# Selective state-space scan, mixture-of-experts layer and gated feed-forward layer

A Trainium2 kernel in raw Bass, and a series of changes to it. Each change is traced through the code, then its result is given.

The kernel walks the tokens in chunks, and five engines each follow a task order in which every task names how many chunks ahead or behind it works. ACT turns the projections into the softplus terms of `delta`, the decays and the rows of B and C; PE spreads one row of B over all partitions through PSUM; the Vector engine scans the states; Pool multiplies them by C, and PE sums the products. Later tasks route tokens to experts through row buffers in DRAM, apply layer norms and run the gated feed-forward. Many buffers have two or three slots, and `x_abs` and `dinv` reuse `zb` and `sp`. Counting semaphores alone order the engines, with wait values computed from the chunk number and step.

## The inputs

The reference program's inputs, by name, type and shape:

~~~text
L0_attn_x: float32 [8, 1024, 128]
L0_attn_A_log: float32 [128, 16]
L0_attn_D_param: float32 [128]
L0_attn_Wd: float32 [128, 128]
L0_attn_bd: float32 [128]
L0_attn_WB: float32 [128, 16]
L0_attn_bB: float32 [16]
L0_attn_WC: float32 [128, 16]
L0_attn_bC: float32 [16]
L0_attn_Wr: float32 [128, 4]
L0_attn_br: float32 [4]
L0_attn_up_w: float32 [4, 128, 512]
L0_attn_up_b: float32 [4, 512]
L0_attn_down_w: float32 [4, 512, 128]
L0_attn_down_b: float32 [4, 128]
L0_attn_ln_w: float32 [128]
L0_attn_ln_b: float32 [128]
L0_ffn_w_gate: int32 [384, 128]
L0_ffn_w_up: int32 [384, 128]
L0_ffn_w_down: int32 [128, 384]
~~~

## The kernel

This version passes the check below. Parts that the changes do not touch are left out, as marked.

~~~python
from contextlib import ExitStack
import numpy as np
import concourse.bass as bass
from concourse import mybir
F32 = mybir.dt.float32
F32R = mybir.dt.float32r
BF16 = mybir.dt.bfloat16
I32 = mybir.dt.int32
U32 = mybir.dt.uint32
ALU = mybir.AluOpType
ACT = mybir.ActivationFunctionType
X = mybir.AxisListType.X
NB, L, D = 8, 1024, 128
S = 16
E, F = 4, 512
NF = F // 128
H = 384
NH = H // 128
HALF = 512
NJ = HALF // 128
EPS = 1e-5
INV127 = 1.0 / 127.0
CLIP_B, CLIP_H = 2.0, 100.0
SAFE_B, SAFE_H = 1.98, 90.0
NDECAY, NSTATE, NPROD, NC, NW = 6, 3, 3, 3, 3
ROWS = 128
MAX_BLOCKS = L // ROWS + E - 1
W_DOWN, W_UPB = F, 2 * F
W_COLS = 2 * F + NF
WARM = 26
EXP_LN = "natural_log_exp_and_others"
FIRST, LATE = 8, 9
SETUP = 21
# ... lines 34 to 51 left out
CHUNKS = []
# ... lines 53 to 55 left out
NCH = len(CHUNKS)
PE_ORDER = [
# ... lines 58 to 77 left out
ACT_ORDER = [
    (-2, "silu", 7), (-3, "gate", 1, 2), (-2, "result", 7), (-2, "silu", 8), (-2, "result", 8), (-2, "silu", 9),
    (-2, "silu", 10), (-2, "result", 9), (0, "decay", 0), (-2, "result", 10), (-3, "norm", 1, 2), (0, "decay", 1),
    (-1, "y_copy"), (0, "decay", 2), (-1, "yT_copy"), (0, "decay", 3), (0, "decay", 4), (1, "z_copy"), (1, "bc_copy"),
    (0, "decay", 5), (1, "softplus"), (0, "decay", 6), (0, "decay", 7), (-2, "norm", 0, 1), (-2, "x_high", 0),
    (0, "decay", 8), (-2, "x_low", 0), (0, "decay", 9), (-2, "gate", 0, 0), (-2, "gate", 0, 1), (-2, "gate", 0, 2),
    (-1, "router_exp"), (0, "decay", 10), (0, "decay", 11), (-1, "sort_copy", 0), (0, "decay", 12), (-1, "silu", 0),
    (1, "bc_mid"), (-1, "silu", 1), (-1, "result", 0), (-1, "silu", 2), (-1, "sort_copy", 1), (-1, "result", 1),
    (-1, "sort_copy", 2), (1, "widen"), (1, "x_scaled"), (-1, "silu", 3), (-1, "result", 2), (0, "decay", 13),
    (0, "decay", 14), (-2, "norm", 1, 1), (0, "decay", 15), (-1, "result", 3), (-1, "silu", 4), (-2, "norm", 0, 2),
    (-1, "silu", 5), (-1, "result", 4), (-2, "x_high", 1), (-1, "silu", 6), (-2, "x_low", 1), (-1, "result", 5),
    (-2, "gate", 1, 0), (-2, "gate", 1, 1), (-1, "result", 6),
]
DVE_ORDER = [
    (0, "scan", 8), (0, "scan_rest", 8), (-2, "ff_mul", 0, 0), (-2, "ff_mul", 0, 1), (1, "b_max"), (0, "scan", 9), (0, "scan_rest", 9), (-2, "ff_mul", 0, 2),
    (0, "scan", 10), (0, "scan_rest", 10), (1, "bc_low"), (-2, "affine", 1), (-2, "stats", 1, 1), (-2, "aggr", 1, 1), (0, "scan", 11), (0, "scan_rest", 11), (1, "bound", 0),
    (-2, "stats", 0, 2), (-2, "aggr", 0, 2), (0, "scan", 12), (0, "scan_rest", 12), (0, "scan", 13), (0, "scan_rest", 13), (1, "dx"), (1, "bound", 1), (1, "over"),
    (-2, "ff_mul", 1, 0), (-2, "ff_mul", 1, 1), (-1, "router_pick"), (-2, "ff_mul", 1, 2), (0, "scan", 14), (0, "scan_rest", 14),
    (1, "flag"), (-2, "stats", 1, 2), (-2, "aggr", 1, 2), (0, "scan", 15), (0, "scan_rest", 15), (1, "scan", 0), (1, "scan_rest", 0), (1, "scan", 1), (1, "scan_rest", 1), (1, "scan", 2), (1, "scan_rest", 2),
    (0, "router_shift"), (1, "scan", 3), (1, "scan_rest", 3), (0, "slots"), (-1, "combine", 0), (1, "scan", 4), (1, "scan_rest", 4), (-1, "stats", 0, 0), (-1, "aggr", 0, 0),
    (1, "scan", 5), (1, "scan_rest", 5), (-1, "centre", 0), (1, "scan", 6), (1, "scan_rest", 6), (-1, "affine", 0), (-1, "stats", 0, 1), (-1, "aggr", 0, 1), (1, "scan", 7), (1, "scan_rest", 7),
    (-1, "combine", 1), (-1, "stats", 1, 0), (-1, "aggr", 1, 0), (-1, "centre", 1), (2, "delta"),
]
POOL_ORDER = [
    (-1, "prod", 12), (-1, "prod", 13), (-1, "prod", 14), (-3, "rstd", 1, 2), (-1, "prod", 15), (0, "prod", 0),
    (-2, "gather", 0), (-2, "gather", 1), (-2, "gather", 2), (0, "prod", 1), (-2, "gather", 3), (-2, "gather", 4),
    (0, "prod", 2), (-1, "scatter", 0), (0, "prod", 3), (-1, "scatter", 1), (0, "prod", 4), (-2, "x_shift", 1),
    (-2, "gather", 5), (-2, "gather", 6), (-2, "rstd", 0, 0), (-1, "scatter", 2), (-2, "gather", 7),
    (-1, "scatter", 3), (-2, "rstd", 0, 1), (-1, "scatter", 4), (0, "prod", 5), (-1, "scatter", 5),
    (-1, "scatter", 6), (-1, "scatter", 7), (-2, "rstd", 1, 0), (0, "prod", 6), (0, "prod", 7), (1, "bc_rest"),
    (0, "prod", 8), (0, "prod", 9), (1, "bound_input"), (-2, "rstd", 1, 1), (0, "prod", 10), (-1, "x_shift", 0),
    (-2, "rstd", 0, 2), (0, "prod", 11),
]
SP_ORDER = [
    (-2, "c", 4), (-3, "weights", 0), (-3, "weights", 1), (-3, "weights", 2), (-2, "c", 5), (-2, "c", 6),
    (-2, "c", 7), (-3, "rows"), (-2, "c", 8), (-2, "c", 9), (-2, "c", 10), (-3, "weights", 3), (-3, "x"),
    (-3, "weights", 4), (-3, "weights", 5), (-2, "c", 11), (-2, "c", 12), (-3, "weights", 6), (-2, "c", 13),
    (-3, "weights", 7), (-3, "weights", 8), (-2, "c", 14), (-3, "weights", 9), (-1, "over"), (-3, "store", 0),
    (-3, "weights", 10), (-2, "c", 15), (-1, "c", 0), (-1, "c", 1), (0, "xT"), (-3, "store", 1), (-3, "store", 2),
    (-1, "c", 2), (-1, "c", 3),
]
PE_FIRST = [
]
ACT_FIRST = [
]
DVE_FIRST = [
]
POOL_FIRST = [
]
SP_FIRST = [
]
PE_LAST = [
# ... lines 130 to 135 left out
ACT_LAST = [
    (-1, "silu", 7), (-2, "gate", 1, 2), (-1, "result", 7), (-1, "silu", 8), (-1, "result", 8), (-1, "silu", 9),
    (-1, "silu", 10), (-1, "result", 9), (-1, "result", 10), (-2, "norm", 1, 2), (-1, "norm", 0, 1),
    (-1, "x_high", 0), (-1, "x_low", 0), (-1, "gate", 0, 0), (-1, "gate", 0, 1), (-1, "gate", 0, 2),
    (-1, "norm", 1, 1), (-1, "x_high", 1), (-1, "x_low", 1), (-1, "gate", 1, 0), (-1, "gate", 1, 1),
    (-1, "gate", 1, 2), (-1, "norm", 0, 2), (-1, "norm", 1, 2),
]
DVE_LAST = [
    (-1, "affine", 1), (-1, "stats", 1, 1), (-1, "aggr", 1, 1), (-1, "ff_mul", 0, 0), (-1, "ff_mul", 0, 1), (-1, "ff_mul", 0, 2),
    (-1, "ff_mul", 1, 0), (-1, "ff_mul", 1, 1), (-1, "ff_mul", 1, 2), (-1, "stats", 0, 2), (-1, "aggr", 0, 2), (-1, "stats", 1, 2), (-1, "aggr", 1, 2),
]
POOL_LAST = [
    (-1, "x_shift", 1), (-2, "rstd", 1, 2), (-1, "gather", 0), (-1, "gather", 1), (-1, "gather", 2),
    (-1, "gather", 3), (-1, "gather", 4), (-1, "gather", 5), (-1, "rstd", 0, 0), (-1, "gather", 6), (-1, "gather", 7),
    (-1, "rstd", 0, 1), (-1, "rstd", 1, 0), (-1, "rstd", 1, 1), (-1, "rstd", 0, 2), (-1, "rstd", 1, 2),
]
SP_LAST = [
# ... lines 153 to 161 left out
def ff_bank(c, h):
    return "T" if c.n == NCH - 1 and h == 1 else "D"
# ... lines 164 to 196 left out
def iterations():
    ahead = [t[0] for order in (PE_ORDER, ACT_ORDER, DVE_ORDER, POOL_ORDER, SP_ORDER) for t in order]
    return range(-max(ahead), NCH - min(ahead))
def tasks(first, order, last):
    own = {tuple(t) for t in first} | {(NCH + k, *task) for k, *task in last}
    for n, *task in first:
        yield (CHUNKS[n], *task)
    for i in iterations():
        for ahead, *task in order:
            if 0 <= i + ahead < NCH and exists(CHUNKS[i + ahead], task) and (i + ahead, *task) not in own:
                yield (CHUNKS[i + ahead], *task)
    for k, *task in last:
        yield (CHUNKS[NCH + k], *task)
def count_fills():
    number, so_far = {}, {}
    for c, *task in tasks(PE_FIRST, PE_ORDER, PE_LAST):
        if task[0] not in ("spread", "skip", "add", "ff_part", "warm"):
            for b in banks_of(c, task):
                so_far[b] = so_far.get(b, 0) + 1
                number[b, c.n, tuple(task)] = so_far[b]
    return number
FILLS = count_fills()
def fills(bank, c, task):
    return FILLS[bank, c.n, tuple(task)]
def ssm_moe_ffn_kernel(nc, xT, x, a_log, d_param, wd, bd, wbc, bbc, wr, br, w_pack, biases, aux,
                       ln_w, ln_b, wg, wu, wdn, ident_c, sel_c, rev_c, out):
    ctx = ExitStack()
    with ctx:
        def sb(name, shape, dt=F32):
            return ctx.enter_context(nc.sbuf_tensor(name, shape, dt))
        def pb(name, shape, dt=F32):
            return ctx.enter_context(nc.psum_tensor(name, shape, dt))
        def sem(name):
            return ctx.enter_context(nc.semaphore(name))
# ... lines 231 to 244 left out
        lnb_sb = sb("lnb_sb", [128, D])
        ident = sb("ident", [128, D])
        identb = sb("identb", [128, 128], BF16)
        minus_ident = sb("minus_ident", [128, 128], F32R)
        ident127 = sb("ident127", [128, 128])
        selcol = sb("selcol", [128, S])
        sel = sb("sel", [128, S, 128], BF16)
        aux_sb = sb("aux_sb", [128, 129 + L // ROWS + MAX_BLOCKS])
        bias3 = sb("bias3", [96, D], BF16)
        of_block = sb("of_block", [96, 2, MAX_BLOCKS], BF16)
        lower = sb("lower", [128, 128], BF16)
        onesb = sb("onesb", [128, 128], BF16)
        ones_col = sb("ones_col", [128, 1])
        minus_half = sb("minus_half", [128, NJ])
        minus_one = sb("minus_one", [128, NJ])
        eps = sb("eps", [128, 2, NJ])
        limits = sb("limits", [128, 4])
        xT_sb = sb("xT_sb", [D, 2, L])
        zb = sb("zb", [D, L])
        sp = sb("sp", [D, L])
        bcf = sb("bcf", [128, L])
        parts = sb("parts", [128, 2, L], BF16)
        bmax = sb("bmax", [128, 2 * NJ], BF16)
        delta = sb("delta", [D, 2, L])
        dx = sb("dx", [D, 2, L])
        dinv = sp
        x_abs = zb
        bnd = sb("bnd", [D, L])
# ... lines 273 to 317 left out
        c_rows = nc.dram_tensor("c_rows", (2, S, L), F32, kind="Internal").ap()
        rows_in = nc.dram_tensor("rows_in", (MAX_BLOCKS * ROWS, D), F32, kind="Internal").ap()
        rows_out = nc.dram_tensor("rows_out", (MAX_BLOCKS * ROWS, D), F32, kind="Internal").ap()
# ... lines 321 to 332 left out
        late_ready = sem("late_ready")
        xT_in = [sem(f"xT_in{k}") for k in range(2)]
        xt_in = sem("xt_in")
        out_done = [sem(f"out_done{h}") for h in range(2)]
        parts_high = sem("parts_high")
        rest_ready = sem("rest_ready")
        parts_mid = sem("parts_mid")
        parts_ready = sem("parts_ready")
        c_stored = sem("c_stored")
        softplus_steps = sem("softplus_steps")
        delta_ready = sem("delta_ready")
        dx_ready = sem("dx_ready")
        x_abs_ready = sem("x_abs_ready")
# ... lines 346 to 388 left out
        def wait(eng, s, value):
            if value > 0:
                eng.wait_ge(s, value)
        def tokens(t, c, h):
            return t[:, h * HALF:h * HALF + c.hw]
        block = ctx.enter_context(nc.Block())
        @block.sync
        def _(sp_):
            def load_c(c, s):
                g = S * c.n + s
                if s == 0:
                    sp_.wait_ge(c_stored, 16 * (c.n + 1))
                wait(sp_, prod_ready, g - NC + 1)
                sp_.dma_start(c_wide[:, g % NC, 0:c.w], c_rows[c.n % 2, s:s + 1, 0:c.w].to_broadcast([D, c.w])
                              ).then_inc(c_in[g % NC], 16)
            def run(c, name, *args):
                n = c.n
                if name == "c":
                    load_c(c, *args)
                if name == "x":
                    for h in range(2):
                        wait(sp_, affined[h], c.with_half[h])
                    sp_.dma_start(xt[:, 0:c.tiles, :], x[c.b, c.t0:c.t0 + c.w, :].rearrange("(j p) d -> p j d", p=ROWS)
                                  ).then_inc(xt_in, 16)
                if name == "xT" and n > 0:
                    wait(sp_, state_ready, S * (c.n - 1))
                    wait(sp_, x_abs_ready, c.n - 1)
                    wait(sp_, skip_summed, c.n - 1)
                    wait(sp_, dx_ready, c.n - 1)
                    sp_.dma_start(xT_sb[:, c.n % 2, 0:c.w], xT[c.b][:, c.t0:c.t0 + c.w]).then_inc(xT_in[c.n % 2], 16)
                if name == "over":
                    sp_.wait_ge(flag_steps, 2 * n + 1)
                    sp_.dma_start(over_row[:, :], over[:, :]).then_inc(over_in, 16)
                if name == "weights":
                    (k,) = args
                    q = c.blocks0 + k
                    if k == 0:
                        sp_.wait_ge(blocks_ready, 2 * c.n + 1)
                    wait(sp_, result_ready, q - NW + 1)
                    e = sp_.value_load(block_expert[0:1, c.n % 2, k:k + 1], min_val=0, max_val=E - 1)
                    sp_.dma_start(weights[:, q % NW, :], w_pack[bass.ds(e, 1), :, :].rearrange("o p w -> p (o w)")
                                  ).then_inc(weights_in[q % NW], 16)
                if name == "rows":
                    sp_.wait_ge(scattered, 16 * (c.tiles0 + c.tiles))
                    wait(sp_, turned, c.groups0)
                    for g, (k0, k1) in enumerate(c.groups):
                        sp_.dma_start(y_sorted[:, k0:k1, :], rows_in.rearrange("(k p) d -> p k d", p=ROWS)[:, k0:k1, :]
                                      ).then_inc(sorted_in[g], 16)
                if name == "store":
                    (g,) = args
                    k0, k1 = c.groups[g]
                    sp_.wait_ge(result_ready, c.blocks0 + k1)
                    if g == 0:
                        wait(sp_, stored, 16 * c.groups0)
                        for h in range(2):
                            wait(sp_, gathered[h], 16 * NJ * c.with_half[h])
                    sp_.dma_start(rows_out.rearrange("(k p) d -> p k d", p=ROWS)[:, k0:k1, :], result[:, k0:k1, :]
                                  ).then_inc(stored, 16)
# ... lines 447 to 474 left out
            sp_.wait_ge(c_stored, 16 * NCH)
            sp_.wait_ge(stored, 16 * (CHUNKS[-1].groups0 + len(CHUNKS[-1].groups)))
            for h in range(2):
                sp_.wait_ge(out_done[h], 16 * (CHUNKS[-1].with_half[h] + (CHUNKS[-1].halves > h)))
        @block.tensor
        def _(pe):
            def spread_b(c, s, h):
                g = S * c.n + s
                p = c if s > 0 else CHUNKS[c.n - 1]
                if h == 0 and g > 0 and p.halves == 2:
                    pe.wait_ge(first_scanned, c.twos0 + s if s > 0 else p.twos0 + S)
                else:
                    wait(pe, state_ready, g)
                if s == 0:
                    pe.wait_ge(parts_ready, c.n + 1)
                    if c.n == 0:
                        pe.wait_ge(setup_dve, SETUP)
                pe.matmul(tokens(psB, c, h), sel[:, s, :], parts[:, c.n % 2, h * HALF:h * HALF + c.hw],
                          start=True, stop=True).then_inc(b_ready, 1)
            def add_turned(c, term, src, first, last, done):
                for j in range(c.tiles):
                    mm = pe.matmul(psY[:, j, :], src[:, j * ROWS:(j + 1) * ROWS], ident[:, :], is_transpose=True,
                                   start=(first and j % NJ == 0), stop=last, skip_group_check=True)
                mm.then_inc(done, 1)
            def add_skip(c):
                wait(pe, y_copied, c.n)
                pe.wait_ge(xT_in[c.n % 2], 16 * (c.n // 2 + 1))
                for j in range(c.tiles):
                    mm = pe.matmul(psY[:, j, :], xT_sb[:, c.n % 2, j * ROWS:(j + 1) * ROWS], diag[:, :],
                                   start=(j % NJ == 0), stop=False, skip_group_check=True)
                mm.then_inc(skip_summed, 1)
            def add_state(c, s):
                g = S * c.n + s
                pe.wait_ge(prod_ready, g + 1)
                add_turned(c, s, prod[:, g % NPROD, :], False, s == S - 1, summed)
            def add_ff(c, h, m):
                u, d = f"U{(m + NH) % 2}", ff_bank(c, h)
                pe.wait_ge(drained[u], fills(u, c, ("ff_up", h, m + NH)))
                for j in range(c.hj):
                    cols = slice(j * 128, (j + 1) * 128)
                    mm = pe.matmul(bank[d][:, cols], hh[:, m, cols], wdn_sb[:, m, :], start=False,
                                   stop=(m == NH - 1), skip_group_check=True)
                if m == NH - 1:
                    mm.then_inc(filled[d], 1)
            def keep_clock(c):
                pe.wait_ge(state_ready, S * (c.n + 1))
                pe.wait_ge(gathered[0], 16 * NJ * (c.with_half[0] + 1))
                for k in range(WARM):
                    pe.matmul(psB[:, 0:HALF], sel[:, 0, :], parts[:, c.n % 2, 0:HALF], start=True, stop=True)
            def fill(b, c, task):
                wait(pe, drained[b], fills(b, c, task) - 1)
            def run(c, name, *args):
                if name == "spread":
                    return spread_b(c, *args)
                if name == "skip":
# ... lines 530 to 539 left out
                if name in ("z", "bc"):
                    pe.wait_ge(xT_in[n % 2], 16 * (n // 2 + 1))
                    for h in range(c.halves):
                        fill(banks[h], c, task)
# ... lines 544 to 639 left out
                if name == "x_rest":
# ... lines 641 to 644 left out
                    pe.matmul(bank[d][:, 0:c.hw], minus_ident[:, :], x1h[:, 0:c.hw], start=False, stop=True,
                              skip_group_check=True).then_inc(filled[d], 1)
                if name == "ff_up":
                    h, k = args
# ... lines 649 to 668 left out
        def _(act):
            table = ["exp"]
            nc.scalar.preload_act_table_set(EXP_LN)
            def exp_table():
                if table[0] != "exp":
                    nc.scalar.preload_act_table_set(EXP_LN)
                    table[0] = "exp"
            act.wait_ge(first_in, 16 * FIRST)
            nc.scalar.activation(a_sb[:, :], a_sb[:, :], ACT.Exp).then_inc(setup_act, 1)
            act.wait_ge(setup_act, 1)
            nc.scalar.activation(a_sb[:, :], a_sb[:, :], ACT.Copy, scale=-1.0).then_inc(consts_ready, 1)
            act.wait_ge(consts_ready, 1)
            def run(c, name, *args):
                n = c.n
                w = slice(0, c.w)
                if name == "z_copy":
                    wait(act, flag_steps, 2 * n - 1)
                    for h, u in enumerate(("U0", "U1")[:c.halves]):
                        act.wait_ge(filled[u], fills(u, c, ("z",)))
                        nc.scalar.activation(tokens(zb, c, h), bank[u][:, 0:c.hw], ACT.Identity, bias=bd_sb[:, 0:1]
                                             ).then_inc(drained[u], 1)
                if name == "bc_copy":
                    wait(act, parts_ready, n)
                    wait(act, c_stored, 16 * n)
                    if n > 0:
                        act.wait_ge(drained["T"], fills("T", CHUNKS[n - 1], ("b_turn",)))
                    for h, u in enumerate(("U0", "U1")[:c.halves]):
                        act.wait_ge(filled[u], fills(u, c, ("bc",)))
                        nc.scalar.activation(tokens(bcf, c, h), bank[u][:, 0:c.hw], ACT.Identity, bias=bbc_sb[:, 0:1]
                                             ).then_inc(drained[u], 1)
                    wait(act, b_ready, S * CHUNKS[n - 1].halves0 if n > 0 else 0)
                    wait(act, prod_ready, S * (n - 1))
                    for u in ("U0", "U1")[:c.halves]:
                        act.wait_ge(drained[u], fills(u, c, ("bc",)))
                    nc.scalar.activation(parts[:, n % 2, w], bcf[:, w], ACT.Copy).then_inc(parts_high, 1)
                    act.dma_start(c_rows[n % 2, :, w], bcf[S:2 * S, w]).then_inc(c_stored, 16)
                if name == "bc_mid":
                    act.wait_ge(rest_ready, n + 1)
                    nc.scalar.activation(parts[64:128, n % 2, w], rest[64:128, w], ACT.Copy).then_inc(parts_mid, 1)
                if name == "softplus":
                    exp_table()
                    wait(act, flag_steps, 2 * n - 1)
                    for u in ("U0", "U1")[:c.halves]:
                        act.wait_ge(drained[u], fills(u, c, ("z",)))
                    nc.scalar.activation(sp[:, w], zb[:, w], ACT.Abs).then_inc(softplus_steps, 1)
                    act.wait_ge(softplus_steps, 3 * n + 1)
                    nc.scalar.activation(sp[:, w], sp[:, w], ACT.Exp, scale=-1.0).then_inc(softplus_steps, 1)
                    act.wait_ge(softplus_steps, 3 * n + 2)
                    nc.scalar.activation(sp[:, w], sp[:, w], ACT.Ln, bias=1.0).then_inc(softplus_steps, 1)
                if name == "x_scaled":
                    act.wait_ge(xT_in[n % 2], 16 * (n // 2 + 1))
                    act.wait_ge(delta_ready, n + 1)
                    nc.scalar.activation(x_abs[:, w], xT_sb[:, n % 2, w], ACT.Abs).then_inc(x_abs_ready, 1)
                if name == "widen":
                    act.wait_ge(delta_ready, n + 1)
                    nc.scalar.activation(dinv[:, w], delta[:, n % 2, w], ACT.Identity, bias=inv_alpha[:, 0:1]
                                         ).then_inc(dinv_ready, 1)
                if name == "decay":
                    (s,) = args
                    exp_table()
                    g = S * n + s
                    act.wait_ge(delta_ready, n + 1)
                    wait(act, state_ready, g - NDECAY + 1)
                    nc.scalar.activation(decay[:, g % NDECAY, w], delta[:, n % 2, w], ACT.Exp, scale=a_sb[:, s:s + 1]
                                         ).then_inc(decay_ready, 1)
                if name == "y_copy":
                    act.wait_ge(summed, S * (n + 1))
# ... lines 736 to 743 left out
                if name == "yT_copy":
                    if n > 0:
                        act.wait_ge(filled["T"], fills("T", CHUNKS[n - 1], ("logits",)))
                    for h, t in enumerate(banks_of(c, ("yT_turn",))):
                        act.wait_ge(filled[t], fills(t, c, ("yT_turn",)))
                        nc.scalar.activation(tokens(yT, c, h), bank[t][:, 0:c.hw], ACT.Copy).then_inc(drained[t], 1)
                        act.wait_ge(drained[t], fills(t, c, ("yT_turn",)))
                        act.sem_inc(yT_copied, 1)
# ... lines 752 to 837 left out
        def _(dve):
            v = nc.vector
            steps = [0]
            def setup(ins):
                steps[0] += 1
                ins.then_inc(setup_dve, 1)
                dve.wait_ge(setup_dve, steps[0])
# ... lines 845 to 858 left out
            setup(v.tensor_reduce(inv_alpha[:, :], a_sb[:, :], X, ALU.max))
            setup(v.tensor_scalar(inv_alpha[:, :], inv_alpha[:, :], -1.0, 1e-30, ALU.mult, ALU.max))
            setup(v.reciprocal(inv_alpha[:, :], inv_alpha[:, :]))
            v.memset(peak[:, :], 0.0).then_inc(consts_ready, 1)
            dve.wait_ge(consts_ready, 2)
            v.memset(first_block[:, 0:1], 0.0).then_inc(consts_ready, 1)
            setup(v.tensor_copy(sel[:, :, :], selcol[:, :].rearrange("p (s o) -> p s o", o=1).to_broadcast([128, S, 128])))
            setup(v.tensor_scalar(minus_ident[:, :], ident[:, :], -1.0, None, ALU.mult))
            setup(v.tensor_scalar(ident127[:, :], ident[:, :], 127.0, None, ALU.mult))
            dve.wait_ge(ff_in, 48)
            stage = prod[:, 0:2, :].rearrange("p n t -> p (n t)").bitcast(I32)
            setup(v.tensor_copy(wg_sb[:, :], stage[:, 0:H]))
            setup(v.tensor_copy(wu_sb[:, :], stage[:, H:2 * H]))
            setup(v.tensor_copy(wdn_sb[:, :, :].rearrange("p m d -> p (m d)"), stage[:, 2 * H:3 * H]))
            assert steps[0] == SETUP
            def wide(t, n, d, partitions=128):
                return t.rearrange("p (n o) -> p n o", o=1).to_broadcast([partitions, n, d])
            def again(t, n, d, partitions=128):
                return t.rearrange("p (o e) -> p o e", o=1).to_broadcast([partitions, n, d])
# ... lines 878 to 895 left out
            def slow_input(c):
                p = psB[:, 0:c.w]
                v.tensor_tensor(p, delta[:, c.n % 2, 0:c.w], p, ALU.mult).then_inc(slow_steps, 1)
                dve.wait_ge(slow_steps, 1)
                v.tensor_scalar(p, p, CLIP_B, -CLIP_B, ALU.min, ALU.max).then_inc(slow_steps, 1)
                dve.wait_ge(slow_steps, 2)
                dve.sem_clear(slow_steps)
                v.tensor_tensor(p, p, xT_sb[:, c.n % 2, 0:c.w], ALU.mult).then_inc(inp_ready, c.halves)
            def slow_scan(c, s):
                g = S * c.n + s
                a = decay[:, g % NDECAY, :]
                st = state[:, g % NSTATE, :]
                def step(now, before):
                    if before is None:
                        v.tensor_copy(st[:, now], psB[:, now]).then_inc(slow_steps, 1)
                    else:
                        v.scalar_tensor_tensor(out=st[:, now], in0=a[:, now], scalar=before,
                                               in1=psB[:, now], op0=ALU.mult, op1=ALU.add).then_inc(slow_steps, 1)
                    dve.wait_ge(slow_steps, 1)
                    v.tensor_scalar(st[:, now], st[:, now], CLIP_H, -CLIP_H, ALU.min, ALU.max
                                    ).then_inc(slow_steps, 1)
                    dve.wait_ge(slow_steps, 2)
                    dve.sem_clear(slow_steps)
# ... lines 919 to 924 left out
            def run(c, name, *args):
                n = c.n
                w = slice(0, c.w)
                if name == "b_max":
                    dve.wait_ge(filled["T"], fills("T", c, ("b_turn",)))
                    v.tensor_reduce(bmax[:, 0:c.tiles],
                                    bank["T"][:, 0:32 * c.tiles].rearrange("p (j s) -> p j s", s=32)[:, :, 0:S],
                                    X, ALU.max, apply_absolute_value=True).then_inc(drained["T"], 1)
                if name == "delta":
                    dve.wait_ge(softplus_steps, 3 * (n + 1))
                    wait(dve, decay_ready, S * (n - 1))
                    v.scalar_tensor_tensor(out=delta[:, n % 2, w], in0=zb[:, w], scalar=0.0, in1=sp[:, w],
                                           op0=ALU.max, op1=ALU.add).then_inc(delta_ready, 1)
                if name == "dx":
                    dve.wait_ge(xT_in[n % 2], 16 * (n // 2 + 1))
                    dve.wait_ge(delta_ready, n + 1)
                    v.tensor_tensor(dx[:, n % 2, w], delta[:, n % 2, w], xT_sb[:, n % 2, w], ALU.mult
                                    ).then_inc(dx_ready, 1)
                if name == "bc_low":
                    dve.wait_ge(parts_mid, n + 1)
                    v.tensor_tensor(parts[96:128, n % 2, w], rest[96:128, w], parts[96:128, n % 2, w], ALU.subtract
                                    ).then_inc(parts_ready, 1)
                if name == "bound":
                    (h,) = args
                    dve.wait_ge(delta_ready, n + 1)
                    dve.wait_ge(parts_ready, n + 1)
                    dve.wait_ge(filled["T"], fills("T", c, ("b_spread", h)))
                    dve.wait_ge(bnd_ready, n + 1)
# ... lines 953 to 956 left out
                    v.tensor_tensor_reduce(tokens(bnd, c, h), tokens(bnd, c, h), cols, 1.0, 0.0,
                                           ALU.mult, ALU.max, peak[:, 2 + h:3 + h]).then_inc(drained["T"], 1)
                if name == "over":
                    dve.wait_ge(drained["T"], fills("T", c, ("b_spread", c.halves - 1)))
                    v.tensor_tensor(over[:, :], peak[:, :], limits[:, :], ALU.is_gt).then_inc(flag_steps, 1)
                if name == "flag":
                    dve.wait_ge(over_in, 16 * (n + 1))
                    v.tensor_reduce(clip_flag[:, :], over_row[:, :], X, ALU.max).then_inc(flag_steps, 1)
                    dve.wait_ge(flag_steps, 2 * n + 2)
                if name == "router_shift":
# ... lines 967 to 975 left out
                    dve.wait_ge(drained["T"], fills("T", c, ("logits",)))
                    v.tensor_reduce(rsmall[:, 0, j], rs[:, j, :], X, ALU.max).then_inc(router_steps, 1)
                    dve.wait_ge(router_steps, 7 * n + 1)
                    v.tensor_tensor(rs[:, j, :], rs[:, j, :], wide(rsmall[:, 0, j], c.tiles, E), ALU.subtract
                                    ).then_inc(router_steps, 2)
                    dve.wait_ge(router_steps, 7 * n + 3)
                    v.scalar_tensor_tensor(out=rcode[:, j, :], in0=rs[:, j, :], scalar=0.0,
                                           in1=again(rev_sb[:, :], c.tiles, E),
                                           op0=ALU.is_equal, op1=ALU.mult).then_inc(router_steps, 1)
                    dve.wait_ge(router_steps, 7 * n + 4)
                    v.tensor_reduce(rsmall[:, 1, j], rcode[:, j, :], X, ALU.max).then_inc(router_steps, 1)
                    dve.wait_ge(router_steps, 7 * n + 5)
                    v.tensor_tensor(chosen[:, j, :], rcode[:, j, :], wide(rsmall[:, 1, j], c.tiles, E), ALU.is_equal
# ... lines 989 to 1130 left out
                if name == "scan_rest":
# ... lines 1132 to 1135 left out
                    with dve.Else():
                        dve.wait_ge(inp_ready, S * c.halves0 + s * c.halves + 2)
                        dve.wait_ge(first_scanned, c.twos0 + s + 1)
                        v.tensor_tensor_scan(state[:, g % NSTATE, HALF:c.w], decay[:, g % NDECAY, HALF:c.w],
# ... lines 1140 to 1143 left out
            def keep_state(c, s):
                g = S * c.n + s
                if c.n + 1 < NCH and CHUNKS[c.n + 1].follows:
                    dve.wait_ge(state_ready, g + 1)
                    v.tensor_copy(carry[:, s:s + 1], state[:, g % NSTATE, c.w - 1:c.w])
# ... lines 1149 to 1152 left out
        def _(pool):
            g_ = nc.gpsimd
            def run(c, name, *args):
                n = c.n
                w = slice(0, c.w)
                if name == "prod":
                    (s,) = args
                    g = S * n + s
                    if g == 0:
                        pool.wait_ge(setup_dve, SETUP)
                    pool.wait_ge(state_ready, g + 1)
                    pool.wait_ge(c_in[g % NC], 16 * (g // NC + 1))
                    wait(pool, summed, g - NPROD + 1)
                    g_.tensor_tensor(prod[:, g % NPROD, w], state[:, g % NSTATE, w], c_wide[:, g % NC, w], ALU.mult
                                     ).then_inc(prod_ready, 1)
                if name == "bc_rest":
                    pool.wait_ge(parts_high, n + 1)
                    wait(pool, flag_steps, 2 * n - 1)
                    g_.tensor_tensor(rest[:, w], bcf[:, w], parts[:, n % 2, w], ALU.subtract).then_inc(rest_ready, 1)
                if name == "bound_input":
                    pool.wait_ge(x_abs_ready, n + 1)
                    pool.wait_ge(dinv_ready, n + 1)
                    pool.wait_ge(parts_ready, n + 1)
                    g_.tensor_tensor(bnd[:, w], dinv[:, w], x_abs[:, w], ALU.mult).then_inc(bnd_ready, 1)
                if name == "scatter":
                    (j,) = args
                    if j == 0:
                        pool.wait_ge(zeroed, 32)
                        pool.wait_ge(slots_ready, n + 1)
                        pool.wait_ge(y_copied, n + 1)
                        for m in range(3):
                            wait(pool, sorted_in[m], 16 * c.with_group[m])
                        wait(pool, scattered, 16 * c.tiles0)
                    g_.indirect_dma_start(rows_in, bass.IndirectOffsetOnAxis(slot[:, n % 2, j:j + 1].bitcast(U32), 0),
                                          ytok[:, n % 2, j, :], None).then_inc(scattered, 16)
                if name == "gather":
                    (j,) = args
                    if j == 0:
                        pool.wait_ge(stored, 16 * (c.groups0 + len(c.groups)))
                    if j % NJ == 0:
                        wait(pool, mixed[j // NJ], c.with_half[j // NJ])
                    g_.indirect_dma_start(chosen_out[:, j, :], None, rows_out,
                                          bass.IndirectOffsetOnAxis(slot[:, n % 2, j:j + 1].bitcast(U32), 0)
                                          ).then_inc(gathered[j // NJ], 16)
                if name == "rstd":
                    h, k = args
                    turn = c.with_half[h]
                    hj = slice(0, c.hj)
                    pool.wait_ge(stats_steps[h], 3 * turn + k + 1)
                    wait(pool, normed[h], 2 * turn + max(k - 1, 0))
                    g_.tensor_tensor(ve[:, h, hj], mv[:, h, hj, 1], eps[:, int(k == 2), hj], ALU.add
                                     ).then_inc(rstd_steps, 1)
                    if k == 0:
                        pool.wait_ge(rstd_steps, 1)
                        pool.sem_clear(rstd_steps)
                        g_.tensor_tensor(rstd[:, h, hj], ve[:, h, hj], minus_half[:, hj], ALU.pow
                                         ).then_inc(rstd_ready[h], 1)
                        return
                    g_.tensor_tensor(minus_mean[:, h, hj], mv[:, h, hj, 0], minus_one[:, hj], ALU.mult
                                     ).then_inc(rstd_steps, 1)
                    pool.wait_ge(rstd_steps, 2)
                    g_.tensor_tensor(rstd[:, h, hj], ve[:, h, hj], minus_half[:, hj], ALU.pow).then_inc(rstd_steps, 1)
                    pool.wait_ge(rstd_steps, 3)
                    pool.sem_clear(rstd_steps)
                    g_.tensor_tensor(shift[:, h, hj], minus_mean[:, h, hj], rstd[:, h, hj], ALU.mult
                                     ).then_inc(rstd_ready[h], 1)
                if name == "x_shift":
                    (h,) = args
                    jj = slice(h * NJ, h * NJ + c.hj)
                    if n == 0 and h == 0:
                        pool.wait_ge(consts_in, 16 * LATE)
                    pool.wait_ge(xt_in, 16 * (n + 1))
                    lb = lnb_sb[:, :].rearrange("p (o d) -> p o d", o=1).to_broadcast([128, c.hj, D])
                    g_.tensor_tensor(xt[:, jj, :], xt[:, jj, :], lb, ALU.add).then_inc(shifted[h], 1)
            for t in tasks(POOL_FIRST, POOL_ORDER, POOL_LAST):
                run(*t)
def kernel(**inputs):
# ... lines 1230 to 1232 left out
    x = np.ascontiguousarray(a["attn_x"])
    wb, wc = a["attn_WB"], a["attn_WC"]
    none = np.zeros((D, 32), wb.dtype)
    pad = np.zeros(32, wb.dtype)
    bcb = np.concatenate([a["attn_bB"], a["attn_bC"]])
    sel = np.zeros((128, S), np.float32)
    for row in (0, 64, 96):
        sel[row:row + S] = np.eye(S, dtype=np.float32)
    up_w, down_w = a["attn_up_w"], a["attn_down_w"]
    w_pack = np.concatenate([
        up_w, down_w.reshape(E, NF, 128, D).transpose(0, 2, 1, 3).reshape(E, 128, NF * D),
        a["attn_up_b"].reshape(E, NF, 128).transpose(0, 2, 1),
    ], axis=2)
# ... lines 1246 to 1248 left out
        np.broadcast_to(np.arange(MAX_BLOCKS, dtype=np.float32), (128, MAX_BLOCKS)),
        np.where(np.arange(128) % 32 < E, np.arange(128) % 32, -1).astype(np.float32).reshape(128, 1),
    ], axis=1)
    arrays = {
        "xT": x.transpose(0, 2, 1), "x": x, "a_log": a["attn_A_log"], "d_param": a["attn_D_param"].reshape(D, 1),
        "wd": a["attn_Wd"], "bd": a["attn_bd"].reshape(D, 1),
        "wbc": np.concatenate([wb, wc, none, wb, wc, wb, wc], axis=1),
        "bbc": np.concatenate([bcb, pad, bcb, bcb]).reshape(128, 1),
        "wr": a["attn_Wr"], "br": a["attn_br"].reshape(1, E), "w_pack": w_pack,
        "biases": a["attn_down_b"], "aux": aux,
        "ln_w": a["attn_ln_w"].reshape(1, D),
        "ln_b": a["attn_ln_b"].reshape(1, D), "wg": a["ffn_w_gate"].T, "wu": a["ffn_w_up"].T,
        "wdn": a["ffn_w_down"].T, "ident": np.eye(128, dtype=np.float32), "sel": sel,
        "rev": np.arange(E, 0, -1, dtype=np.float32).reshape(1, E),
# ... lines 1263 to 1265 left out
    for name, v in arrays.items():
        v = np.ascontiguousarray(v)
        feed[f"in_{name}"] = v
        args.append(nc.dram_tensor(f"in_{name}", v.shape, mybir.dt.from_np(v.dtype), kind="ExternalInput").ap())
    out = nc.dram_tensor("out", (NB, L, D), F32, kind="ExternalOutput").ap()
# ... lines 1271 to 1274 left out
~~~

## The check

Each version is built for the chip and then run in the instruction-level simulator with its race detector on. The run must end, and the outputs must be finite and agree with the reference within bounds. A version can fail by a data race (a PSUM bank conflict among them), a semaphore race, a deadlock, NaN or inf, wrong values, a read of memory that it has not written, or a refusal by the build. The simulator fills memory that was never written with NaN and refuses most reads of bytes that still belong to an earlier tile.

## Change 1, to the kernel above

~~~diff
--- before.py
+++ after.py
@@ -90,7 +90,7 @@
 ]
 DVE_ORDER = [
     (0, "scan", 8), (0, "scan_rest", 8), (-2, "ff_mul", 0, 0), (-2, "ff_mul", 0, 1), (1, "b_max"), (0, "scan", 9), (0, "scan_rest", 9), (-2, "ff_mul", 0, 2),
-    (0, "scan", 10), (0, "scan_rest", 10), (1, "bc_low"), (-2, "affine", 1), (-2, "stats", 1, 1), (-2, "aggr", 1, 1), (0, "scan", 11), (0, "scan_rest", 11), (1, "bound", 0),
+    (0, "scan", 10), (0, "scan_rest", 10), (-2, "affine", 1), (-2, "stats", 1, 1), (-2, "aggr", 1, 1), (0, "scan", 11), (0, "scan_rest", 11), (1, "bound", 0),
     (-2, "stats", 0, 2), (-2, "aggr", 0, 2), (0, "scan", 12), (0, "scan_rest", 12), (0, "scan", 13), (0, "scan_rest", 13), (1, "dx"), (1, "bound", 1), (1, "over"),
     (-2, "ff_mul", 1, 0), (-2, "ff_mul", 1, 1), (-1, "router_pick"), (-2, "ff_mul", 1, 2), (0, "scan", 14), (0, "scan_rest", 14),
     (1, "flag"), (-2, "stats", 1, 2), (-2, "aggr", 1, 2), (0, "scan", 15), (0, "scan_rest", 15), (1, "scan", 0), (1, "scan_rest", 0), (1, "scan", 1), (1, "scan_rest", 1), (1, "scan", 2), (1, "scan_rest", 2),
@@ -248,7 +248,7 @@
         minus_ident = sb("minus_ident", [128, 128], F32R)
         ident127 = sb("ident127", [128, 128])
         selcol = sb("selcol", [128, S])
-        sel = sb("sel", [128, S, 128], BF16)
+        sel = sb("sel", [128, S], F32R)
         aux_sb = sb("aux_sb", [128, 129 + L // ROWS + MAX_BLOCKS])
         bias3 = sb("bias3", [96, D], BF16)
         of_block = sb("of_block", [96, 2, MAX_BLOCKS], BF16)
@@ -263,7 +263,7 @@
         zb = sb("zb", [D, L])
         sp = sb("sp", [D, L])
         bcf = sb("bcf", [128, L])
-        parts = sb("parts", [128, 2, L], BF16)
+        parts = sb("parts", [128, 2, L], F32R)
         bmax = sb("bmax", [128, 2 * NJ], BF16)
         delta = sb("delta", [D, 2, L])
         dx = sb("dx", [D, 2, L])
@@ -336,7 +336,6 @@
         out_done = [sem(f"out_done{h}") for h in range(2)]
         parts_high = sem("parts_high")
         rest_ready = sem("rest_ready")
-        parts_mid = sem("parts_mid")
         parts_ready = sem("parts_ready")
         c_stored = sem("c_stored")
         softplus_steps = sem("softplus_steps")
@@ -489,7 +488,7 @@
                     pe.wait_ge(parts_ready, c.n + 1)
                     if c.n == 0:
                         pe.wait_ge(setup_dve, SETUP)
-                pe.matmul(tokens(psB, c, h), sel[:, s, :], parts[:, c.n % 2, h * HALF:h * HALF + c.hw],
+                pe.matmul(tokens(psB, c, h), sel[:, s:s + 1].to_broadcast([128, 128]), parts[:, c.n % 2, h * HALF:h * HALF + c.hw],
                           start=True, stop=True).then_inc(b_ready, 1)
             def add_turned(c, term, src, first, last, done):
                 for j in range(c.tiles):
@@ -520,7 +519,7 @@
                 pe.wait_ge(state_ready, S * (c.n + 1))
                 pe.wait_ge(gathered[0], 16 * NJ * (c.with_half[0] + 1))
                 for k in range(WARM):
-                    pe.matmul(psB[:, 0:HALF], sel[:, 0, :], parts[:, c.n % 2, 0:HALF], start=True, stop=True)
+                    pe.matmul(psB[:, 0:HALF], sel[:, 0:1].to_broadcast([128, 128]), parts[:, c.n % 2, 0:HALF], start=True, stop=True)
             def fill(b, c, task):
                 wait(pe, drained[b], fills(b, c, task) - 1)
             def run(c, name, *args):
@@ -704,7 +703,7 @@
                     act.dma_start(c_rows[n % 2, :, w], bcf[S:2 * S, w]).then_inc(c_stored, 16)
                 if name == "bc_mid":
                     act.wait_ge(rest_ready, n + 1)
-                    nc.scalar.activation(parts[64:128, n % 2, w], rest[64:128, w], ACT.Copy).then_inc(parts_mid, 1)
+                    nc.scalar.activation(parts[64:96, n % 2, w], rest[64:96, w], ACT.Copy).then_inc(parts_ready, 1)
                 if name == "softplus":
                     exp_table()
                     wait(act, flag_steps, 2 * n - 1)
@@ -862,7 +861,7 @@
             v.memset(peak[:, :], 0.0).then_inc(consts_ready, 1)
             dve.wait_ge(consts_ready, 2)
             v.memset(first_block[:, 0:1], 0.0).then_inc(consts_ready, 1)
-            setup(v.tensor_copy(sel[:, :, :], selcol[:, :].rearrange("p (s o) -> p s o", o=1).to_broadcast([128, S, 128])))
+            setup(v.tensor_copy(sel[:, :], selcol[:, :]))
             setup(v.tensor_scalar(minus_ident[:, :], ident[:, :], -1.0, None, ALU.mult))
             setup(v.tensor_scalar(ident127[:, :], ident[:, :], 127.0, None, ALU.mult))
             dve.wait_ge(ff_in, 48)
@@ -940,10 +939,6 @@
                     dve.wait_ge(delta_ready, n + 1)
                     v.tensor_tensor(dx[:, n % 2, w], delta[:, n % 2, w], xT_sb[:, n % 2, w], ALU.mult
                                     ).then_inc(dx_ready, 1)
-                if name == "bc_low":
-                    dve.wait_ge(parts_mid, n + 1)
-                    v.tensor_tensor(parts[96:128, n % 2, w], rest[96:128, w], parts[96:128, n % 2, w], ALU.subtract
-                                    ).then_inc(parts_ready, 1)
                 if name == "bound":
                     (h,) = args
                     dve.wait_ge(delta_ready, n + 1)
@@ -1168,7 +1163,7 @@
                 if name == "bc_rest":
                     pool.wait_ge(parts_high, n + 1)
                     wait(pool, flag_steps, 2 * n - 1)
-                    g_.tensor_tensor(rest[:, w], bcf[:, w], parts[:, n % 2, w], ALU.subtract).then_inc(rest_ready, 1)
+                    g_.tensor_tensor(rest[:, w], bcf[:, w], parts[:, n % 2, w].bitcast(F32), ALU.subtract).then_inc(rest_ready, 1)
                 if name == "bound_input":
                     pool.wait_ge(x_abs_ready, n + 1)
                     pool.wait_ge(dinv_ready, n + 1)
@@ -1236,7 +1231,7 @@
     pad = np.zeros(32, wb.dtype)
     bcb = np.concatenate([a["attn_bB"], a["attn_bC"]])
     sel = np.zeros((128, S), np.float32)
-    for row in (0, 64, 96):
+    for row in (0, 64):
         sel[row:row + S] = np.eye(S, dtype=np.float32)
     up_w, down_w = a["attn_up_w"], a["attn_down_w"]
     w_pack = np.concatenate([
@@ -1252,8 +1247,8 @@
     arrays = {
         "xT": x.transpose(0, 2, 1), "x": x, "a_log": a["attn_A_log"], "d_param": a["attn_D_param"].reshape(D, 1),
         "wd": a["attn_Wd"], "bd": a["attn_bd"].reshape(D, 1),
-        "wbc": np.concatenate([wb, wc, none, wb, wc, wb, wc], axis=1),
-        "bbc": np.concatenate([bcb, pad, bcb, bcb]).reshape(128, 1),
+        "wbc": np.concatenate([wb, wc, none, wb, wc, none], axis=1),
+        "bbc": np.concatenate([bcb, pad, bcb, pad]).reshape(128, 1),
         "wr": a["attn_Wr"], "br": a["attn_br"].reshape(1, E), "w_pack": w_pack,
         "biases": a["attn_down_b"], "aux": aux,
         "ln_w": a["attn_ln_w"].reshape(1, D),
~~~

The change stores `parts` as two F32R pieces instead of three BF16 ones, narrows `sel` to a broadcast column, drops `bc_low` and `parts_mid`, and lets `bc_mid` raise `parts_ready`. Two things are to be checked: whether `parts_ready` raised by `bc_mid` orders every write and read of `rest` and `parts`, and whether the matmul in `spread_b` sums each row of B exactly once.

ACT's `bc_copy` fills all rows of `parts[:, n % 2, w]` and raises `parts_high`. Pool's `bc_rest` waits for that at n + 1, reads `bcf` and `parts`, writes `rest` and raises `rest_ready`. `bc_mid` waits for `rest_ready` at n + 1, copies `rest` over rows 64 to 95 and raises `parts_ready` by 1. So n + 1 in `spread_b`, `bound` and `bound_input` means that `rest` has been read and both pieces stand. The next `bc_copy` waits for that count before it rewrites `bcf`, and the next `bc_rest` waits for the `parts_high` raised after it. The `spread_b` matmuls that read the slot two chunks back are covered by `b_ready` at `S * CHUNKS[n - 1].halves0`.

`wbc` now gives B in rows 0 to 15 and 64 to 79, C in 16 to 31 and 80 to 95, and zeros elsewhere. `sel` is the identity at rows 0 and 64 only, so column s picks rows s and 64 + s: the rounded piece plus its remainder, B once. `to_broadcast([128, 128])` repeats that column, so every output partition receives the same sum.

Verdict: it passes the check.

Result: the version passed the check.

## Change 2, to the kernel above

~~~diff
--- before.py
+++ after.py
@@ -91,12 +91,12 @@
 DVE_ORDER = [
     (0, "scan", 8), (0, "scan_rest", 8), (-2, "ff_mul", 0, 0), (-2, "ff_mul", 0, 1), (1, "b_max"), (0, "scan", 9), (0, "scan_rest", 9), (-2, "ff_mul", 0, 2),
     (0, "scan", 10), (0, "scan_rest", 10), (1, "bc_low"), (-2, "affine", 1), (-2, "stats", 1, 1), (-2, "aggr", 1, 1), (0, "scan", 11), (0, "scan_rest", 11), (1, "bound", 0),
-    (-2, "stats", 0, 2), (-2, "aggr", 0, 2), (0, "scan", 12), (0, "scan_rest", 12), (0, "scan", 13), (0, "scan_rest", 13), (1, "dx"), (1, "bound", 1), (1, "over"),
+    (-2, "stats", 0, 2), (-2, "aggr", 0, 2), (0, "scan", 12), (0, "scan_rest", 12), (0, "scan", 13), (0, "scan_rest", 13), (1, "bound", 1), (1, "over"),
     (-2, "ff_mul", 1, 0), (-2, "ff_mul", 1, 1), (-1, "router_pick"), (-2, "ff_mul", 1, 2), (0, "scan", 14), (0, "scan_rest", 14),
     (1, "flag"), (-2, "stats", 1, 2), (-2, "aggr", 1, 2), (0, "scan", 15), (0, "scan_rest", 15), (1, "scan", 0), (1, "scan_rest", 0), (1, "scan", 1), (1, "scan_rest", 1), (1, "scan", 2), (1, "scan_rest", 2),
     (0, "router_shift"), (1, "scan", 3), (1, "scan_rest", 3), (0, "slots"), (-1, "combine", 0), (1, "scan", 4), (1, "scan_rest", 4), (-1, "stats", 0, 0), (-1, "aggr", 0, 0),
     (1, "scan", 5), (1, "scan_rest", 5), (-1, "centre", 0), (1, "scan", 6), (1, "scan_rest", 6), (-1, "affine", 0), (-1, "stats", 0, 1), (-1, "aggr", 0, 1), (1, "scan", 7), (1, "scan_rest", 7),
-    (-1, "combine", 1), (-1, "stats", 1, 0), (-1, "aggr", 1, 0), (-1, "centre", 1), (2, "delta"),
+    (-1, "combine", 1), (-1, "stats", 1, 0), (-1, "aggr", 1, 0), (-1, "centre", 1),
 ]
 POOL_ORDER = [
     (-1, "prod", 12), (-1, "prod", 13), (-1, "prod", 14), (-3, "rstd", 1, 2), (-1, "prod", 15), (0, "prod", 0),
@@ -104,8 +104,8 @@
     (0, "prod", 2), (-1, "scatter", 0), (0, "prod", 3), (-1, "scatter", 1), (0, "prod", 4), (-2, "x_shift", 1),
     (-2, "gather", 5), (-2, "gather", 6), (-2, "rstd", 0, 0), (-1, "scatter", 2), (-2, "gather", 7),
     (-1, "scatter", 3), (-2, "rstd", 0, 1), (-1, "scatter", 4), (0, "prod", 5), (-1, "scatter", 5),
-    (-1, "scatter", 6), (-1, "scatter", 7), (-2, "rstd", 1, 0), (0, "prod", 6), (0, "prod", 7), (1, "bc_rest"),
-    (0, "prod", 8), (0, "prod", 9), (1, "bound_input"), (-2, "rstd", 1, 1), (0, "prod", 10), (-1, "x_shift", 0),
+    (-1, "scatter", 6), (-1, "scatter", 7), (-2, "rstd", 1, 0), (0, "prod", 6), (1, "delta"), (0, "prod", 7), (1, "bc_rest"),
+    (0, "prod", 8), (0, "prod", 9), (1, "dx"), (1, "bound_input"), (-2, "rstd", 1, 1), (0, "prod", 10), (-1, "x_shift", 0),
     (-2, "rstd", 0, 2), (0, "prod", 11),
 ]
 SP_ORDER = [
@@ -685,7 +685,8 @@
                     wait(act, flag_steps, 2 * n - 1)
                     for h, u in enumerate(("U0", "U1")[:c.halves]):
                         act.wait_ge(filled[u], fills(u, c, ("z",)))
-                        nc.scalar.activation(tokens(zb, c, h), bank[u][:, 0:c.hw], ACT.Identity, bias=bd_sb[:, 0:1]
+                        nc.scalar.activation(tokens(zb, c, h), bank[u][:, 0:c.hw], ACT.Relu, bias=bd_sb[:, 0:1])
+                        nc.scalar.activation(tokens(sp, c, h), bank[u][:, 0:c.hw], ACT.Abs, bias=bd_sb[:, 0:1]
                                              ).then_inc(drained[u], 1)
                 if name == "bc_copy":
                     wait(act, parts_ready, n)
@@ -710,10 +711,8 @@
                     wait(act, flag_steps, 2 * n - 1)
                     for u in ("U0", "U1")[:c.halves]:
                         act.wait_ge(drained[u], fills(u, c, ("z",)))
-                    nc.scalar.activation(sp[:, w], zb[:, w], ACT.Abs).then_inc(softplus_steps, 1)
-                    act.wait_ge(softplus_steps, 3 * n + 1)
                     nc.scalar.activation(sp[:, w], sp[:, w], ACT.Exp, scale=-1.0).then_inc(softplus_steps, 1)
-                    act.wait_ge(softplus_steps, 3 * n + 2)
+                    act.wait_ge(softplus_steps, 2 * n + 1)
                     nc.scalar.activation(sp[:, w], sp[:, w], ACT.Ln, bias=1.0).then_inc(softplus_steps, 1)
                 if name == "x_scaled":
                     act.wait_ge(xT_in[n % 2], 16 * (n // 2 + 1))
@@ -930,16 +929,6 @@
                     v.tensor_reduce(bmax[:, 0:c.tiles],
                                     bank["T"][:, 0:32 * c.tiles].rearrange("p (j s) -> p j s", s=32)[:, :, 0:S],
                                     X, ALU.max, apply_absolute_value=True).then_inc(drained["T"], 1)
-                if name == "delta":
-                    dve.wait_ge(softplus_steps, 3 * (n + 1))
-                    wait(dve, decay_ready, S * (n - 1))
-                    v.scalar_tensor_tensor(out=delta[:, n % 2, w], in0=zb[:, w], scalar=0.0, in1=sp[:, w],
-                                           op0=ALU.max, op1=ALU.add).then_inc(delta_ready, 1)
-                if name == "dx":
-                    dve.wait_ge(xT_in[n % 2], 16 * (n // 2 + 1))
-                    dve.wait_ge(delta_ready, n + 1)
-                    v.tensor_tensor(dx[:, n % 2, w], delta[:, n % 2, w], xT_sb[:, n % 2, w], ALU.mult
-                                    ).then_inc(dx_ready, 1)
                 if name == "bc_low":
                     dve.wait_ge(parts_mid, n + 1)
                     v.tensor_tensor(parts[96:128, n % 2, w], rest[96:128, w], parts[96:128, n % 2, w], ALU.subtract
@@ -1169,6 +1158,18 @@
                     pool.wait_ge(parts_high, n + 1)
                     wait(pool, flag_steps, 2 * n - 1)
                     g_.tensor_tensor(rest[:, w], bcf[:, w], parts[:, n % 2, w], ALU.subtract).then_inc(rest_ready, 1)
+                if name == "delta":
+                    pool.wait_ge(softplus_steps, 2 * (n + 1))
+                    wait(pool, decay_ready, S * (n - 1))
+                    wait(pool, dx_ready, n - 1)
+                    wait(pool, inp_ready, S * c.halves0 - S * CHUNKS[n - 1].halves if n > 1 else 0)
+                    g_.tensor_tensor(delta[:, n % 2, w], zb[:, w], sp[:, w], ALU.add).then_inc(delta_ready, 1)
+                if name == "dx":
+                    pool.wait_ge(xT_in[n % 2], 16 * (n // 2 + 1))
+                    pool.wait_ge(delta_ready, n + 1)
+                    wait(pool, inp_ready, S * CHUNKS[n - 1].halves0 if n > 0 else 0)
+                    g_.tensor_tensor(dx[:, n % 2, w], delta[:, n % 2, w], xT_sb[:, n % 2, w], ALU.mult
+                                     ).then_inc(dx_ready, 1)
                 if name == "bound_input":
                     pool.wait_ge(x_abs_ready, n + 1)
                     pool.wait_ge(dinv_ready, n + 1)
~~~

The change moves `delta` and `dx` from the Vector engine to Pool and has `z_copy` write Relu into `zb` and Abs into `sp`, shortening `softplus` to two steps. Two things are to be checked: whether the waits in Pool's `delta` and `dx` cover every earlier reader of the slots they overwrite, and whether `zb` and `sp` are complete and free of earlier readers when written and read.

Pool's `delta` of chunk n overwrites slot n % 2, last used by chunk n - 2. `decay_ready` at `S * (n - 1)` covers all sixteen decays of chunks 0 to n - 2, and `dx_ready` at n - 1 covers `dx`. `S * c.halves0 - S * CHUNKS[n - 1].halves` counts every input through chunk n - 2, so `slow_input`, which adds `c.halves` per step, is covered too. `widen` of chunk n - 2 raised the `dinv_ready` that `bound_input` awaited earlier on Pool. `bound` of chunk n - 2, which also awaits `delta_ready`, precedes the `over` of chunk n - 1 that `z_copy` of chunk n waits for. `dx` overwrites its slot after the same input count, `S * CHUNKS[n - 1].halves0`.

`z_copy` waits for `flag_steps` at 2n - 1, raised by `over` of chunk n - 1. That follows `bound`, which awaited `bnd_ready`, so `bound_input` has read `x_abs` (`zb`) and `dinv` (`sp`). The Relu carries no increment, but the Trainium skill's page "PSUM — Partial Sum Buffer" calls ScalarE's queue strict FIFO, and the Abs, Exp and Ln that follow carry theirs. Exp brings `softplus_steps` to 2n + 1 and Ln to 2n + 2, the value `delta` awaits. `widen` and `x_scaled` rewrite both buffers only after `delta_ready` at n + 1. `y_copy` of chunk n - 2, which stands ahead of `softplus` on ACT, needs that chunk's `prod` 15, and Pool runs it before `delta`.

Verdict: it passes the check.

Result: the version passed the check.

## Change 3, on top of change 2

~~~diff
--- before.py
+++ after.py
@@ -711,8 +711,10 @@
                     wait(act, flag_steps, 2 * n - 1)
                     for u in ("U0", "U1")[:c.halves]:
                         act.wait_ge(drained[u], fills(u, c, ("z",)))
+                    nc.scalar.activation(sp[:, w], zb[:, w], ACT.Abs).then_inc(softplus_steps, 1)
+                    act.wait_ge(softplus_steps, 3 * n + 1)
                     nc.scalar.activation(sp[:, w], sp[:, w], ACT.Exp, scale=-1.0).then_inc(softplus_steps, 1)
-                    act.wait_ge(softplus_steps, 2 * n + 1)
+                    act.wait_ge(softplus_steps, 3 * n + 2)
                     nc.scalar.activation(sp[:, w], sp[:, w], ACT.Ln, bias=1.0).then_inc(softplus_steps, 1)
                 if name == "x_scaled":
                     act.wait_ge(xT_in[n % 2], 16 * (n // 2 + 1))
@@ -724,7 +726,6 @@
                                          ).then_inc(dinv_ready, 1)
                 if name == "decay":
                     (s,) = args
-                    exp_table()
                     g = S * n + s
                     act.wait_ge(delta_ready, n + 1)
                     wait(act, state_ready, g - NDECAY + 1)
~~~

The change puts an Abs from `zb` into `sp` back at the head of `softplus`, counts `softplus_steps` by three there, and removes `exp_table()` from `decay`. Two things are to be checked: whether Pool's `delta`, waiting for `2 * (n + 1)`, reads `sp` only after that chunk's Ln, and whether a table set containing Exp is active at every `decay`.

`softplus` of chunk 0 now raises `softplus_steps` three times: Abs to 1, Exp to 2, Ln to 3. Ln itself starts once the count is 2, and it rewrites `sp[:, w]` in place. Pool's `delta` of chunk 0 waits for 2 * (0 + 1) = 2, the very value that releases Ln, then reads `zb` and `sp`. Two engines are let go by one count, one writing `sp` and one reading it, and no line orders them. The gap widens after that: chunk 1 asks for 4, which its Abs already supplies, and chunk 2 asks for 6, which chunk 1's Ln supplies. On a chip too, `delta` could add an Exp result.

A second fault lies in the values. `zb` already holds Relu, so Abs of it overwrites the |z| that `z_copy` put in `sp`; for z = -3 the Ln then gives ln 2 in place of ln(1 + e^-3). It would show only in the outputs, after the race.

Every `decay` waits for `delta_ready` at n + 1, so the first `decay` starts only after chunk 0's faulty `delta`. The race on `sp` comes before the table question.

Verdict: it fails with a data race.

Result: the version failed with a data race.

~~~text
RaceCondition: Single-core race (core 0)
READ(sp) without proper synchronization with prior op WRITE(sp) which is Activation instruction #13, but this READ is only synchronized with Activation instructions through #12.
Prior Instruction I-6645 : ACT Activation wait:S[softplus_steps]>=2 out=[dt.float32@sp_set:[[1024, 128], [1, 1024]]] in=[dt.float32@sp_set:[[1024, 128], [1, 1024]], 1, 1, 0] func=ActivationFunctionType.Ln  update:S[softplus_steps]++1
Current Instruction I-19284 :  PL TensorTensor wait:S[softplus_steps]>=2 out=[dt.float32@delta_set:[[2048, 128], [1, 1024]]] in=[dt.float32@zb_set:[[1024, 128], [1, 1024]], dt.float32@sp_set:[[1024, 128], [1, 1024]]] op=AluOpType.add  update:S[delta_ready]++1
~~~

## Change 4, on top of change 1

~~~diff
--- before.py
+++ after.py
@@ -1163,7 +1163,7 @@
                 if name == "bc_rest":
                     pool.wait_ge(parts_high, n + 1)
                     wait(pool, flag_steps, 2 * n - 1)
-                    g_.tensor_tensor(rest[:, w], bcf[:, w], parts[:, n % 2, w].bitcast(F32), ALU.subtract).then_inc(rest_ready, 1)
+                    g_.tensor_tensor(rest[:, w], bcf[:, w], parts[:, n % 2, w], ALU.subtract).then_inc(rest_ready, 1)
                 if name == "bound_input":
                     pool.wait_ge(x_abs_ready, n + 1)
                     pool.wait_ge(dinv_ready, n + 1)
@@ -1231,7 +1231,7 @@
     pad = np.zeros(32, wb.dtype)
     bcb = np.concatenate([a["attn_bB"], a["attn_bC"]])
     sel = np.zeros((128, S), np.float32)
-    for row in (0, 64):
+    for row in (0, 64, 96):
         sel[row:row + S] = np.eye(S, dtype=np.float32)
     up_w, down_w = a["attn_up_w"], a["attn_down_w"]
     w_pack = np.concatenate([
@@ -1247,8 +1247,8 @@
     arrays = {
         "xT": x.transpose(0, 2, 1), "x": x, "a_log": a["attn_A_log"], "d_param": a["attn_D_param"].reshape(D, 1),
         "wd": a["attn_Wd"], "bd": a["attn_bd"].reshape(D, 1),
-        "wbc": np.concatenate([wb, wc, none, wb, wc, none], axis=1),
-        "bbc": np.concatenate([bcb, pad, bcb, pad]).reshape(128, 1),
+        "wbc": np.concatenate([wb, wc, none, wb, wc, wb, wc], axis=1),
+        "bbc": np.concatenate([bcb, pad, bcb, bcb]).reshape(128, 1),
         "wr": a["attn_Wr"], "br": a["attn_br"].reshape(1, E), "w_pack": w_pack,
         "biases": a["attn_down_b"], "aux": aux,
         "ln_w": a["attn_ln_w"].reshape(1, D),
~~~

The change drops the F32 bitcast of `parts` in `bc_rest` and restores the copies of B and C in columns 96 to 127 of `wbc` and rows 96 to 127 of `bbc`, with matching ones in `sel`. Two things are to be checked: whether the subtract in `bc_rest` reads the F32R `parts` as the intended values, and whether the rows of `parts` selected by `sel` sum to B exactly once.

`bc_copy` writes `parts[:, n % 2, w]` through an ACT Copy into an F32R tile, so the stored words are already rounded. Without the bitcast `bc_rest` addresses the same 4-byte words in the same slot, after the same `parts_high` wait, and `rest` still holds `bcf` minus the rounded piece. This place does not decide.

With the restored columns, `wbc` gives B in rows 0 to 15, 64 to 79 and 96 to 111, and `bbc` adds the bias to all three, so `bc_copy` leaves the rounded B in each group. In the version it starts from, `bc_mid` replaces only rows 64 to 95 with `rest`, and `bc_low`, which used to rewrite rows 96 to 127, is gone. Rows 96 to 111 therefore keep the rounded B.

`sel` is now the identity at rows 0, 64 and 96. Column s sums rows s, 64 + s and 96 + s: high, remainder, high again. `spread_b` writes about 2B into `psB` where B is meant. The scan's input is `delta` times x times that value, so where no clip acts the state's share of y about doubles while the skip term does not, and the outputs miss the reference.

Verdict: it gives wrong values.

Result: the version gave wrong values.

~~~text
output 0 (8, 1024, 128): relative error 2.548e-01 (under 2e-2 is asked for); farthest at (2, 193, 29): -1.730723261833191 for 1.8069044351577759
~~~
